# A change to a kernel

A Trainium2 kernel in raw Bass. Each change is traced through the code before it is run; then its result is given, and at the end why.

## The inputs

From the reference program:

~~~python
kernel_name = 'mk_audio_tower_d1_tok_audfeat256_r4_3b5fea'
~~~

The reference program's inputs, by name, type and shape:

~~~text
x: float32 [4, 750, 128]
L0_tok_kernel: float32 [3, 128, 64]
L0_tok_bias: float32 [64]
L0_tok_beta: float32 [64]
L0_tok_moving_mean: float32 [64]
L0_tok_moving_var: float32 [64]
L0_attn_Wqkv: float32 [64, 1536]
L0_attn_bqkv: float32 [1536]
L0_attn_W0: float32 [512, 64]
L0_attn_b0: float32 [64]
L0_ffn_w1s: float32 [255, 64]
L0_ffn_b1s: float32 [255]
L0_ffn_w2s: float32 [255, 64, 64]
L0_ffn_b2s: float32 [255, 64]
~~~

## The kernel

This version passes the check below. Parts that the changes do not touch are left out, as marked.

~~~python
from contextlib import ExitStack
import numpy as np
import concourse.bass as bass
from concourse import mybir
B, NIN, CIN = 4, 750, 128
TAPS, D = 3, 64
N = NIN - TAPS + 1
H = 8
NPAIR = H // 2
DEPTH = 8
NODES = 2 ** DEPTH - 1
LEAVES = 2 ** (DEPTH - 1)
P = 128
NT = -(-N // P)
START = [min(t * P, N - P) for t in range(NT)]
DUP = NT * P - N
CLASSES = (1, 2, 0)
CLASS_N = {0: 250, 1: 249, 2: 249}
CLASS_AT = {1: 0, 2: 249, 0: 498}
PSUM_AT = {1: 0, 2: 249, 0: 512}
PARTS = {1: (1, 2), 2: (0,)}
HALF = 125
KST = [CLASS_AT[c] + HALF * h for c in CLASSES for h in range(2)]
TOKEN0 = [3 * HALF * h + c for c in CLASSES for h in range(2)]
TT = B * NT
XP = 125
XB = NIN // XP
# ... lines 28 to 37 left out
G = 32
OVG = 96
STAT = LEAVES * G
SLOTS = STAT + OVG * G
ST_TILES, OV_TILES = STAT // P, OVG * G // P
F_TILES = ST_TILES + OV_TILES
C_ONE, C_H, C_ID = D, D + 1, 2 * D + 1
RW = C_ID + 1
# ... lines 46 to 54 left out
def tower(nc, x, k_tok, bias, beta, mean, var, Wqkv, bqkv, W0, b0, w1s, b1s, w2s, b2s, rows, hbuf, out):
    f32, f16, bf16, i32, u32 = (mybir.dt.float32, mybir.dt.float16, mybir.dt.bfloat16,
# ... lines 57 to 61 left out
    with ctx:
        def sb(name, shape, dt=f32):
            return ctx.enter_context(nc.sbuf_tensor(name, shape, dt))
        def sem(name):
            return ctx.enter_context(nc.semaphore(name))
        w7all = sb("w7", [P, (LEAVES + 1) * E1])
        w7 = w7all[:, 0:LEAVES * E1]
# ... lines 69 to 99 left out
        kk = sb("kk", [P, TAPS, D])
# ... lines 101 to 118 left out
        idh = sb("idh", [P, P], f16)
        tri = sb("tri", [P, P], bf16)
        tri_i = sb("tri_i", [P, P], bf16)
        ones = sb("ones", [P, P], bf16)
        sel = sb("sel", [P, 2])
        valid = sb("valid", [P, NT])
        nm = sb("nm", [P, 4, 2 * NT])
        sm = sb("sm", [P, 4, 2 * NT])
        at = sb("at", [P, 8, 2 * NT])
        ln1 = sb("ln1", [P, 2, 4, NT])
        ln2 = sb("ln2", [P, 4, NT])
        slot = sb("slot", [P, TT], i32)
        slf = sb("slf", [P, NT])
        beyond = sb("beyond", [P, NT, 3])
        leaf = sb("leaf", [P, 6])
        leaf16 = sb("leaf16", [P, 2, 6], f16)
        one16 = sb("one16", [P, 2], f16)
        ogi = sb("ogi", [P, 2], i32)
        (c_thr, c_jm, c_j32, c_last, c_new, c_cap, c_d0, c_d1, c_cnt, c_grp, c_on, c_dn, c_up, c_end, c_w, c_n1, c_a,
         c_mid, c_new0) = [slice(n, n + 1) for n in range(19)]
        col = sb("col", [P, 19])
        db = sb("db", [P, 2], bf16)
        pathb = sb("pathb", [P, LEAVES], bf16)
        pathr = sb("pathr", [P, LEAVES], bf16)
        pth = sb("pth", [P, 3, LEAVES])
        giota = sb("giota", [P, LEAVES])
        ind = sb("ind", [P, OVG], bf16)
        gw = sb("gw", [P, 4, DEPTH])
# ... lines 147 to 152 stand in the diff
        xs = va[:, 0:NX * 4 * RW].rearrange("p (r t c) -> p r t c", r=NX, t=4)
        z0 = NX * 4 * RW
        wy = va[:, z0:z0 + 2 * DEPTH * D].rearrange("p (r c) -> p r c", r=2)
        yv = va[:, z0 + 2 * DEPTH * D:z0 + 2 * DEPTH * D + 2 * DEPTH * E1].rearrange(
            "p (r h l o) -> p r h l o", r=2, h=2, o=E1)
        xsT = qk[:].rearrange("p j n -> p (j n)")[:, 0:3 * 512].rearrange("p (r c) -> p r c", r=3)
        NO = 12
        yo = pre[:, 0:NO * D].rearrange("p (r c) -> p r c", r=NO)
# ... lines 161 to 166 stand in the diff
        def banks(k):
            return k + 3 * max(0, k - ST_TILES)
        (s_par, s_w, s_bq, s_w0, s_w1, s_b1, s_tab, s_low, s_fill, s_id, s_segs) = [
            sem(n) for n in ("params_in", "wqkv_in", "bq_in", "w0_in", "w1_in",
                             "b1_in", "table_in", "low_table_in", "rows_filled", "consts_ready", "rows_written")]
        (s_sgn, s_xtp, s_xtc, s_cv, s_h, s_hn, s_sum, s_rs, s_xn, s_hi, s_xhl, s_xhp, s_xhT, s_wh, s_wq, s_bnb, s_kq,
         s_hb) = [sem(n) for n in (
            "signs", "x_blocks_T", "x_blocks_copied", "conv_done", "bn_scaled", "h_ready", "ln_sums", "ln_rstd", "ln_x",
            "x_hi", "x_lo", "xhat_T", "xhat_copied", "wq_hi", "wq_split", "bn_rows", "kq_ready", "h_plus_b0")]
        (s_full, s_fa, s_fd, s_score, s_exp, s_first, s_pf, s_max, s_qc, s_kc, s_lo, s_prod, s_mhi, s_ch, s_cl, s_cb) = [sem(n) for n in (
            "bank_filled", "bank_freed_by_act", "bank_freed_by_dve", "scores", "exps", "first_qk_out", "first_qk", "maxima", "qk_hi_q", "qk_hi_k", "qk_lo", "qk_prod",
            "vw0_hi", "bias_row_hi", "bias_row_lo", "bias_rows")]
        s_hw = [sem(f"h_rows_written{g}") for g in range(B)]
        s_hr = [sem(f"h_rows_in{b}") for b in range(B)]
        s_xin = [sem(f"x_in{b}") for b in range(B)]
        s_xsr = [sem(f"rows_in{r}") for r in range(NX)]
        s_outr = [sem(f"out_written{r}") for r in range(NO)]
        s_st = [sem(f"stacks_in{r}") for r in range(3)]
        (s_dd, s_ex, s_at, s_wyv, s_hy, s_h2, s_c2, s_ss2, s_xh2, s_mt, s_gelu) = [sem(n) for n in (
            "diag_shifted", "diag_exp", "at_ready", "av_weighted", "av_added", "h2_sums", "ln2_squares", "ln2_sumsq",
            "xhat2_ready", "leaf_of_token", "gelu_done")]
# ... lines 188 to 195 stand in the diff
            def link(ins):
                n[0] += 1
                ins.then_inc(s, 1)
                engine.wait_ge(s, n[0])
            return link
        NU = B * NPAIR
        AHEAD = 2
        LASTB = NU - NPAIR
        FIRST = [("xb", 2), ("xb", 3), ("cv", 1)]
        def fills(u, i):
            b, ph = u // NPAIR - 1, u % NPAIR
            f = []
            if 1 <= u <= NU and i < 3:
                f.append(("d", u - 1, i))
            if u + AHEAD < NU and 3 <= i <= 6:
                f.append(("q" if i < 5 else "k", u + AHEAD, 2 - i % 2))
            f += {(0, 2): [("wt", 0)], (0, 8): [("wm", 0)], (0, 10): [("wt", 1)], (1, 1): [("xh", 1)],
                  (1, 8): [("wm", 1)], (1, 10): [("wt", 2)], (1, 11): [("cv", 2)], (2, 8): [("wm", 2)], (2, 9): [("cb", 0)],
                  (2, 11): [("cv", 3)], (3, 8): [("xh", 2)], (3, 10): [("w1", 0)], (4, 6): [("xh", 3)]}.get((u, i), [])
            if 0 <= b < B - 1 and ph < 2 and i in (7, 9, 11):
                f.append(("yt", b, 3 * ph + (i - 7) // 2))
            if u == NU - 2:
                f += {4: [("yp", LASTB, 0)], 6: [("yp", LASTB, 1)], 8: [("yp", LASTB + 1, 0)],
                      10: [("yp", LASTB + 1, 1)]}.get(i, [])
            if u == NU - 1:
                f += {5: [("t", b, 0)], 6: [("t", b, 1)], 7: [("L", b, 0)], 8: [("L", b, 1)], 9: [("yp", u - 1, 0)],
                      10: [("A", b, 0)], 11: [("yp", u - 1, 1)]}.get(i, [])
# ... lines 223 to 272 left out
        def _(sp):
# ... lines 274 to 285 left out
            sp.dma_start(b0r[:], b0.partition_broadcast(P)).then_inc(s_b0, 16)
# ... lines 287 to 289 left out
            sp.dma_start(w1T[D:D + 1, 0:NODES], b1s.unsqueeze(0)).then_inc(s_b1, 16)
# ... lines 291 to 301 left out
            def h_in(b, groups):
# ... lines 303 to 305 left out
                for t in range(NT):
                    m = min(HALF, CLASS_N[CLASSES[t // 2]] - HALF * (t % 2))
                    r0 = b * N + TOKEN0[t]
                    sp.dma_start(xrow[0:m, b * NT + t, C_H:C_ID], hbuf[r0:r0 + 3 * m - 2:3, :]).then_inc(s_hr[b], 16)
            wv = w2s.rearrange("n d o -> d n o")
            for w in range(NU):
# ... lines 312 to 340 left out
                if w == 5:
                    sp.dma_start(rows.rearrange("(t p) c -> p t c", p=P),
                                 zrow[:].unsqueeze(1).to_broadcast([P, F_TILES, RW])).then_inc(s_fill, 16)
                if w == 7:
                    sp.dma_start(w7[0:D, :].rearrange("p (n o) -> p n o", o=E1)[:, :, 0:D],
                                 wv[:, LEAVES - 1:, :]).then_inc(s_tab, 16)
                    sp.wait_ge(s_z7, 1)
                    sp.dma_start(w7[D:D + 1, :].rearrange("p (n o) -> p n o", o=E1)[:, :, 0:D],
                                 b2s[LEAVES - 1:, :].unsqueeze(0)).then_inc(s_tab, 16)
            sp.wait_ge(s_score, 2 * NT * NU)
            tv = wlow.rearrange("p (e o) -> p e o", o=E1)[:, :, 0:D]
            bv = b2s.unsqueeze(0)
            for rows_, src in ((slice(0, D), wv), (slice(D, D + 1), bv)):
                if src is bv:
                    sp.wait_ge(s_zl, LOWZ)
# ... lines 356 to 364 left out
            def load_rows(k):
                if k >= NX:
                    for t in range(4 * (k - NX), 4 * (k - NX) + 4):
                        sp.wait_ge(s_outr[t % NO], 16 * (t // NO + 1))
                sp.dma_start(xs[:, k % NX], rv[:, 4 * k:4 * k + 4, :]).then_inc(s_xsr[k % NX], 16)
            for k in range(ST_TILES // 4):
                load_rows(k)
            sp.wait_ge(s_goff, 1)
            groups = sp.value_load(nact[0:1, 0:1], min_val=0, max_val=OVG)
            for k in range(ST_TILES // 4, F_TILES // 4):
                with sp.If(groups > 4 * (4 * k - ST_TILES)):
                    load_rows(k)
            for k in range(ST_TILES - NO, ST_TILES):
                sp.wait_ge(s_outr[k % NO], 16 * (k // NO + 1))
            for m in range(ST_TILES // 4, F_TILES // 4):
                with sp.If(groups > 4 * (4 * m - ST_TILES)):
                    for k in range(4 * m, 4 * m + 4):
                        sp.wait_ge(s_outr[k % NO], 16 * (k // NO + 1))
        @block.gpsimd
        def _(pool):
# ... lines 385 to 394 left out
            link(gp.tensor_scalar(bnp[:, 0:1], par[:, 3:4], BN_EPS, 1.0, ALU.add, ALU.mult))
            link(gp.tensor_tensor(bnp[:, 2:3], bnp[:, 0:1], half[0:D, 0:1], ALU.pow))
            link(gp.tensor_tensor(bnp[:, 1:2], par[:, 0:1], par[:, 2:3], ALU.subtract))
            link(gp.tensor_tensor(bnp[:, 1:2], bnp[:, 1:2], bnp[:, 2:3], ALU.mult))
            link(gp.tensor_tensor(bnp[:, 1:2], bnp[:, 1:2], par[:, 1:2], ALU.add))
            link(gp.tensor_scalar(bnp[:, 0:1], bnp[:, 2:3], 4.0, 0.0, ALU.mult, ALU.add))
            pool.sem_inc(s_bnp, 1)
# ... lines 402 to 428 left out
            link(gp.tensor_scalar(beyond[:, :, 2], valid[:], -float(BIG), float(BIG), ALU.mult, ALU.add))
            link(gp.memset(zrow[:, C_ID:C_ID + 1].bitcast(i32), BIG))
# ... lines 431 to 441 left out
            def h_bias(b):
                if b == 0:
                    pool.wait_ge(s_b0, 16)
                pool.wait_ge(s_hr[b], 16 * NT)
                hv = xrow[0:XP, b * NT:(b + 1) * NT, C_H:C_ID]
                gp.tensor_tensor(hv, hv, b0r[0:XP].unsqueeze(1).to_broadcast([XP, NT, D]), ALU.add).then_inc(s_hb, 1)
            def token_numbers():
                for t in range(TT):
                    b, j = divmod(t, NT)
                    gp.iota(xrow[:, t, C_ID:C_ID + 1].bitcast(i32), pattern=[[0, 1]], base=b * N + TOKEN0[j],
# ... lines 452 to 454 left out
                pool.sem_inc(s_z7, 1)
            def path_matrix():
                gp.iota(giota[:], pattern=[[1, LEAVES]], base=0, channel_multiplier=0,
# ... lines 458 to 461 left out
                link(gp.memset(col[:, c_w], float(LEAVES)))
                for lv in range(1, DEPTH):
                    link(gp.affine_select(out=col[:, c_w], in_=col[:, c_w], compare_op=ALU.is_ge,
                                          fill=float(LEAVES // 2 ** lv), base=2 ** lv - 2, pattern=[[0, 1]],
                                          channel_multiplier=-1))
                link(gp.tensor_tensor(col[:, c_a], col[:, c_n1], col[:, c_w], ALU.mult))
                link(gp.tensor_scalar(col[:, c_a], col[:, c_a], -float(LEAVES), 1.0, ALU.add, ALU.mult))
                link(gp.tensor_scalar(col[:, c_mid], col[:, c_w], 0.5, 0.0, ALU.mult, ALU.add))
                link(gp.tensor_tensor(col[:, c_mid], col[:, c_mid], col[:, c_a], ALU.add))
                link(gp.tensor_tensor(col[:, c_end], col[:, c_w], col[:, c_a], ALU.add))
                for n, (c, f) in enumerate(((c_a, -1.0), (c_mid, 2.0), (c_end, -1.0))):
                    link(gp.tensor_scalar(pth[:, n, :], giota[:], col[:, c], f, ALU.is_ge, ALU.mult))
                link(gp.tensor_tensor(pth[:, 0, :], pth[:, 0, :], pth[:, 1, :], ALU.add))
                link(gp.tensor_tensor(pth[:, 0, :], pth[:, 0, :], pth[:, 2, :], ALU.add))
                link(gp.affine_select(out=pathb[:], in_=pth[:, 0, :], compare_op=ALU.is_ge, fill=0.0, base=LEAVES - 2,
                                      pattern=[[0, LEAVES]], channel_multiplier=-1))
                link(gp.tensor_scalar(pathr[:], pathb[:], 0.5, 1.0, ALU.is_ge, ALU.mult))
# ... lines 479 to 481 left out
            def leaf_columns():
                pool.wait_ge(*freed["w1", 0])
                pool.wait_ge(s_b1, 16)
                link(gp.tensor_copy(w1_columns(w7, slice(0, LEAVES)), w1T[:, LEAVES - 1:NODES]))
                pool.sem_inc(s_wc, 1)
            def low_columns():
                for e0, lvs in LOW:
                    m, k = 2 ** lvs[-1], len(lvs)
                    for i, lv in enumerate(lvs):
                        n = 2 ** lv
                        last = gp.tensor_copy(
                            w1_columns(wlow, slice(e0 + i, e0 + m * k, k)).rearrange("p (n r) -> p n r", n=n),
                            w1T[:, n - 1:2 * n - 1].unsqueeze(2).to_broadcast([E1, n, m // n]))
                link(last)
# ... lines 496 to 506 left out
            def qk_prod(w):
# ... lines 508 to 511 left out
                gp.tensor_tensor(qk[:, w % 3, 0:N], q32[:, w % 2, 0:N], k32[:, w % 2, 0:N],
                                 ALU.mult).then_inc(s_prod, 1)
# ... lines 514 to 517 left out
            def add_heads(b, t):
# ... lines 519 to 522 left out
                hv = xrow[0:XP, k, C_H:C_ID]
# ... lines 524 to 527 left out
            def add_pair(w):
# ... lines 529 to 531 left out
                hv = xrow[0:XP, TT - NT:TT, C_H:C_ID]
# ... lines 533 to 536 left out
            def ln2_squares(b):
                pool.wait_ge(s_h2, b + 1)
                bt = slice(b * NT, (b + 1) * NT)
                link(gp.tensor_scalar(ln2[:, 2, :], ln2[:, 0, :], -1.0 / D, 0.0, ALU.mult, ALU.add))
                link(gp.tensor_tensor(cent[:, 0], xrow[:, bt, C_H:C_ID],
                                      ln2[:, 2, :].unsqueeze(2).to_broadcast([P, NT, D]), ALU.add))
                gp.tensor_tensor(sq[:], cent[:, 0], cent[:, 0], ALU.mult).then_inc(s_c2, 1)
            def ln2_rstd(b):
                pool.wait_ge(s_ss2, b + 1)
                link(gp.tensor_scalar(ln2[:, 2, :], ln2[:, 1, :], 1.0 / D, LN_EPS, ALU.mult, ALU.add))
                link(gp.tensor_tensor(ln2[:, 3, :], ln2[:, 2, :], half[:, 0:NT], ALU.pow))
            def ln2_x(b):
                bt = slice(b * NT, (b + 1) * NT)
                gp.tensor_tensor(xrow[:, bt, 0:D], cent[:, 0],
                                 ln2[:, 3, :].unsqueeze(2).to_broadcast([P, NT, D]), ALU.mult).then_inc(s_xh2, 1)
# ... lines 552 to 565 left out
            link(gp.memset(xrow[:, :, C_H:C_ID], 0.0))
# ... lines 567 to 584 left out
                if u == 3:
                    rstd1(3)
                    h_bias(0)
                    h_bias(1)
                if u == 4:
                    leaf_columns()
                if u == 7:
                    h_bias(2)
                    h_bias(3)
                if 0 <= b < B - 1 and ph < 2:
                    for t in range(3 * ph, 3 * ph + 3):
                        add_heads(b, t)
                if u == NU - 2:
                    add_pair(LASTB)
                if 0 <= b < B - 1 and ph == 2:
                    ln2_squares(b)
                if b >= 1 and ph == 3 and b < B - 1:
                    own_slots(b - 1)
                if NU - 2 <= u < NU:
                    add_pair(u - 1)
                if u == NU:
                    ln2_rstd(B - 1)
                    pool.sem_inc(s_rs2, 1)
            own_slots(B - 2)
            pool.wait_ge(s_zl, LOWZ)
            low_columns()
            own_slots(B - 1)
            outf = out.rearrange("b n o -> (b n) o")
# ... lines 613 to 618 stand in the diff
                                      bounds_check=T - 1, oob_is_err=False).then_inc(s_outr[k % NO], 16)
            for k in range(ST_TILES):
                rows_out(k)
            for m in range(ST_TILES // 4, F_TILES // 4):
                with pool.If(groups > 4 * (4 * m - ST_TILES)):
                    for k in range(4 * m, 4 * m + 4):
                        rows_out(k)
        @block.tensor
        def _(pe):
            mm = nc.tensor.matmul
            pe.wait_ge(s_id, 1)
            def take(f):
                if number[f] >= 2:
                    pe.wait_ge(*freed[order[number[f] - 2]])
                return zone(f)
            def x_blocks(b, z):
                pe.wait_ge(s_sgn, b + 1)
                xp = z[:, 0:384].bitcast(bf16).rearrange("p (j n) -> p j n", j=XB)
                for j in range(XB):
                    last = nc.tensor.transpose(xp[:, j, 0:XP], sgn[:, b * XB + j, :], idb[0:XP, 0:XP])
                return last
            def conv(g, z):
                pe.wait_ge(*(freed["xb", g] if g >= 2 else (s_xtc, 2)))
                if g == 0:
                    pe.wait_ge(s_kq, 1)
                for j, (xb, t) in enumerate(LN_GROUPS[g]):
                    for k in range(TAPS):
                        last = mm(z[:, j * D:(j + 1) * D], xT[:, xb, START[t] + k:START[t] + k + P], kq[:, k, :],
                                  start=(k == 0), stop=(k == TAPS - 1))
                return last
            def xhat_T(g, z):
                pe.wait_ge(s_xhl, g + 1)
                xp = z[:, 0:384].bitcast(f16)
                for j in range(NT):
                    last = nc.tensor.transpose(xp[:, j * P:(j + 1) * P], xhl[:, g % 2, j].rearrange("p a d -> p (a d)"),
                                               idh[:])
                return last
            pe.wait_ge(s_bnp, 1)
            for n in range(2):
                last = mm(Z[3][:, 512 + n * D:512 + (n + 1) * D], bnp[:, n:n + 1].to_broadcast([D, P]), idf[0:D, 0:D],
                          start=True, stop=True)
            last.then_inc(s_bnb, 1)
# ... lines 661 to 664 left out
            def project(kind, w, part, z):
# ... lines 666 to 668 left out
                for c in PARTS[part]:
                    r0, g = divmod(base + c, 3)
                    for a in range(2):
                        last = mm(z[:, PSUM_AT[c] % 512:PSUM_AT[c] % 512 + CLASS_N[c]],
                                  wq[:, a, g * H * D + j * P:g * H * D + (j + 1) * P],
                                  xhT[:, r0:r0 + CLASS_N[c]], start=(a == 0), stop=(a == 1))
                return last
            def diagonal(w, n):
# ... lines 677 to 680 left out
                for t in range(2 * n, 2 * n + 2):
                    last = mm(z[0:XP, t:t + NT + 1:NT], qk[:, w % 3, KST[t]:KST[t] + XP], sel[:],
                              start=True, stop=True)
                if n == 2:
                    last.then_inc(s_full, 1)
            def v_weights_T(g):
                z = take(("wt", g))
                for h in range(H):
                    last = nc.tensor.transpose(z[0:D, h * D:(h + 1) * D], wst[0:D, g * H * D + h:(g + 1) * H * D:H],
                                               idf[0:D, 0:D])
                last.then_inc(s_full, 1)
            def v_times_w0(g):
# ... lines 693 to 695 left out
                for h in range(H):
                    last = mm(z[:, h * D:(h + 1) * D], wvT[:, h].rearrange("p a c -> p (a c)"), w0n[:, h, :],
                              start=True, stop=True)
                last.then_inc(s_full, 1)
            def v_bias_w0():
                z = take(("cb", 0))
                pe.wait_ge(s_bq, 32)
                for h in range(H):
                    last = mm(z[0:3, h * D:(h + 1) * D], bqn[0:D, :, h], w0n[:, h, :], start=True, stop=True)
                last.then_inc(s_full, 1)
# ... lines 706 to 716 left out
            def pair_out(w, n):
# ... lines 718 to 720 left out
                for t in range(4 * n, min(4 * n + 4, NT)):
# ... lines 722 to 726 left out
                    last = mm(zt, pick[:, g, 0:XP], cb[:, js], start=False, stop=True)
                last.then_inc(s_full, 1)
# ... lines 729 to 734 left out
            def x2_T(b, n):
                z = take(("t", b, n))
                pe.wait_ge(s_xh2, b + 1)
                for t in range(3):
                    last = nc.tensor.transpose(z[0:E1, t * HALF:(t + 1) * HALF], xrow[0:XP, b * NT + 3 * n + t, 0:E1],
                                               idf[0:XP, 0:XP])
                last.then_inc(s_full, 1)
# ... lines 742 to 755 left out
            def group_prefix(b):
                z = take(("pf", b))
                pe.wait_ge(s_dg, b + 1)
                for n, m in enumerate((tri, tri_i, ones)):
                    mm(z[:, n:n + 1], m[:], db[:, 0:1], start=True, stop=False)
                    last = mm(z[:, n:n + 1], ones[:], db[:, 1:2], start=False, stop=True)
                last.then_inc(s_full, 1)
            def slots(b):
# ... lines 764 to 766 left out
                for t in range(NT):
# ... lines 768 to 770 left out
                    last = mm(zt[:, 0:2], Xt[:, ts], one16[:], start=False, stop=True)
                last.then_inc(s_full, 1)
            def scores(u, i):
# ... lines 774 to 782 left out
                for a in range(2):
                    for c0, c1 in ((0, 512), (512, N)):
                        last = mm(z[0:XP, c0:c1], kst[:, u % 3, a, hd, KST[t]:KST[t] + XP],
                                  qst[:, u % 3, hd, c0:c1], start=(a == 0), stop=(a == 1))
                last.then_inc(s_score, 1)
# ... lines 788 to 826 left out
            pe.wait_ge(s_bn, 1)
# ... lines 828 to 836 left out
            for f in FIRST:
                fill(f)
            for u in range(NU + NPAIR):
                for i in range(2 * NT):
                    if u < NU:
                        scores(u, i)
                    for f in fills(u, i):
                        fill(f)
            pe.wait_ge(*freed["sl", B - 1])
            mm(Z[3][0:32, 512:512 + OVG], ones[:, 0:32], ind[:], start=True, stop=True).then_inc(s_lam, 1)
            tv = wlow.rearrange("p (e o) -> p e o", o=E1)
            pe.wait_ge(s_tab, 16 * 2)
            pe.wait_ge(s_low, 16 * 2 * sum(2 ** (lvs[-1] - lv) for _, lvs in LOW for lv in lvs))
            pe.wait_ge(s_wc, 2)
            pe.wait_ge(s_zl, LOWZ + 1)
            def xs_T(m):
                pe.wait_ge(s_xsr[m % NX], 16 * (m // NX + 1))
                if m >= 2:
                    pe.wait_ge(s_xc, m - 1)
                for t in range(4):
                    last = nc.tensor.transpose(Z[0][0:D + 1, 512 * (m % 2) + t * P:512 * (m % 2) + (t + 1) * P],
                                               xs[:, m % NX, t, 0:D + 1], idf[:])
                last.then_inc(s_xp, 1)
            def tile_ready(k):
                if k % 4 == 0:
                    pe.wait_ge(s_xc, k // 4 + 1)
            def bank_ready(n):
                if n >= ST_TILES + NY:
# ... lines 865 to 870 stand in the diff
                y = y_bank(k)
                xk = xsT[:, k // 4 % 3, (k % 4) * P:(k % 4 + 1) * P]
                mm(y[:, 0], xk, tv[:, T03 + 4 * (k // 4):T03 + 4 * (k // 4) + 4, :], start=True, stop=True)
                mm(y[:, 1, 0:2], xk, tv[:, T45 + 2 * k:T45 + 2 * k + 2, :], start=True, stop=True)
                for g in range(2):
                    gs = slice(2 * G * g, 2 * G * (g + 1))
                    mm(y[gs, 1, 2], xk[:, gs], tv[:, T6 + 2 * k + g, :], start=True, stop=True)
                for g in range(4):
                    gs = slice(G * g, G * (g + 1))
                    last = mm(y[gs, 1, 3], xk[:, gs], w7[:, (4 * k + g) * E1:(4 * k + g + 1) * E1],
                              start=True, stop=True)
# ... lines 882 to 900 stand in the diff
                    mm(y[:, 0:4 * E1], xg, wlow[:, bass.ds(node(g, 4) * (4 * E1) + T03 * E1, 4 * E1)],
                       start=True, stop=True)
                    mm(y[:, 512:512 + 2 * E1], xg, wlow[:, bass.ds(node(g, 2) * (2 * E1) + T45 * E1, 2 * E1)],
                       start=True, stop=True)
                    mm(y[:, 512 + 2 * E1:512 + 3 * E1], xg, wlow[:, bass.ds(node(g, 1) * E1 + T6 * E1, E1)],
# ... lines 906 to 911 stand in the diff
            for k in range(ST_TILES):
                if k % 4 == 0 and k + 4 < ST_TILES:
                    xs_T(k // 4 + 1)
# ... lines 915 to 925 stand in the diff
            def x_copy(b, z):
                xp = z[:, 0:384].bitcast(bf16).rearrange("p (j n) -> p j n", j=XB)
                return sc_.copy(xT[:, b, :].rearrange("p (n j) -> p n j", j=XB),
                                xp[:, :, 0:XP].rearrange("p j n -> p n j"))
            act.dma_start(kk[:], k_tok.rearrange("t c o -> c t o")).then_inc(s_par, 16)
            for n, t in enumerate((bias, beta, mean, var)):
                act.dma_start(par[:, n:n + 1], t.unsqueeze(1)).then_inc(s_par, 16)
            def w_hi(g):
                if g == 0:
                    act.wait_ge(s_w, 32)
                gs = slice(g * H * D, (g + 1) * H * D)
                sc_.copy(wq[:, 0, gs].rearrange("p (h d) -> p h d", h=H),
                         wst[:, gs].rearrange("p (d h) -> p h d", h=H)).then_inc(s_wh, 1)
            def x_hi(b):
                act.wait_ge(s_xn, b + 1)
                if b >= 2:
                    act.wait_ge(*(full(("xh", b - 2)) if b > 2 else (s_xhp, 1)))
                sc_.copy(xhl[:, b % 2, :, 0, :], xn[:, b % 2]).then_inc(s_hi, 1)
            def xhat_copy(b, z):
                xp = z[:, 0:384].bitcast(f16)
                j = 0
                while j < NT:
                    xb, t = LN_GROUPS[b][j]
                    n = 1
                    while j + n < NT and LN_GROUPS[b][j + n] == (xb, t + n) and t + n < NT - 1:
                        n += 1
                    c0 = START[t]
                    c1 = min(c0 + n * P, START[-1]) if t < NT - 1 else N
                    last = sc_.copy(xhT[:, xb * N + c0:xb * N + c1], xp[:, j * P:j * P + c1 - c0])
                    j += n
                return last
            def qk_out(kind, w, part, z):
# ... lines 958 to 962 left out
                for c in PARTS[part]:
                    g = (base + c) % 3
                    bv = (bq8 if kind == "q" else bq)[:, g * NPAIR + j:g * NPAIR + j + 1]
                    last = sc_.activation(dst[:, CLASS_AT[c]:CLASS_AT[c] + CLASS_N[c]],
                                          z[:, PSUM_AT[c] % 512:PSUM_AT[c] % 512 + CLASS_N[c]], ACT.Identity, bias=bv,
                                          scale=D ** -0.5 if kind == "q" else 1.0)
                return last
# ... lines 970 to 973 left out
            def v_bias_rows():
                act.wait_ge(*full(("cb", 0)))
                sc_.copy(c32[:, 0, :], zone(("cb", 0))[0:3, 0:H * D]).then_inc(s_fa, 1)
                act.wait_ge(*freed["cb", 0])
                act.wait_ge(s_id, 2)
                sc_.copy(cb[0:3, :], c32[:, 0, :]).then_inc(s_ch, 1)
            def v_bias_low():
                act.wait_ge(s_cl, 1)
                sc_.copy(cb[32:35, :], c32[:, 1, :]).then_inc(s_cb, 1)
            def take(f):
# ... lines 984 to 995 left out
                elif kind == "wt":
                    if f[1]:
                        act.wait_ge(*full(("wm", f[1] - 1)))
                    sc_.copy(wvT, z[0:D, 0:H * D].rearrange("p (h c) -> p h c", h=H).unsqueeze(2).to_broadcast(
                        [D, H, 2, D])).then_inc(s_fa, 1)
                elif kind == "w1":
                    act.wait_ge(s_id, 2)
                    sc_.mul(w1T[0:D, NODES:256], idf[0:D, 0:1], 0.0)
                    sc_.copy(w1T[0:D, 0:NODES], z[0:D, 0:NODES]).then_inc(s_fa, 1)
                else:
# ... lines 1006 to 1008 left out
                    sc_.copy(xT2[:, TH * n:TH * n + TH], z[0:E1, 0:TH]).then_inc(s_fa, 1)
            def exps(u, i):
# ... lines 1011 to 1015 left out
                sc_.activation(z, z, ACT.Exp, bias=nm[0:XP, u % 4, i:i + 1],
                               accum_out=sm[0:XP, u % 4, i:i + 1]).then_inc(s_exp, 1)
            def diag_exp(w):
                act.wait_ge(s_dd, w + 1)
                av = at[0:XP, w % 8]
                sc_.activation(av, av, ACT.Exp).then_inc(s_ex, 1)
            def table_zeros():
                act.wait_ge(s_score, 2 * NT * NU)
                m = LOWN * E1 // LOWZ
                for n in range(LOWZ):
                    sc_.copy(wlow[D:P, n * m:(n + 1) * m], zrow[D:P, 0:1].to_broadcast([D, m])).then_inc(s_zl, 1)
                sc_.copy(xsT[D:P].rearrange("p r c -> p (r c)"), zrow[D:P, 0:1].to_broadcast([D, 1536])).then_inc(s_zl, 1)
            def vw0_hi(g):
                act.wait_ge(*full(("wm", g)))
                sc_.copy(mw[:, 0, g * H * D:(g + 1) * H * D], zone(("wm", g))[:, 0:H * D]).then_inc(s_mhi, 1)
            act.wait_ge(s_bnb, 1)
            sc_.copy(bn[:].rearrange("p a d -> p (a d)"), Z[3][:, 512:512 + 2 * D]).then_inc(s_bn, 1)
# ... lines 1033 to 1043 left out
            act.wait_ge(s_bq8, 1)
# ... lines 1045 to 1049 left out
            take(("xb", 3))
            for u in range(NU + NPAIR):
                for i in range(2 * NT):
                    if u < NU:
                        exps(u, i)
                    for f in act_takes(u, i):
                        take(f)
                    if u < 3 and i == 8:
                        vw0_hi(u)
                    if (u, i - 1) in NORMED:
                        x_hi(NORMED[u, i - 1])
                    if (u, i) == (3, 3):
                        v_bias_low()
                    if 1 <= u <= NU and i == 4:
                        diag_exp(u - 1)
                    if (u, i) == (NU, 4):
                        table_zeros()
            act.wait_ge(s_zl, LOWZ + 1)
            sc_.activation(warm[:], half[0:1, 0:1], ACT.Gelu)
            def xs_copy(m):
                act.wait_ge(s_xp, m + 1)
                if m >= 3:
                    act.wait_ge(s_y, banks(4 * (m - 2)))
                sc_.copy(xsT[0:D + 1, m % 3, :], Z[0][0:D + 1, 512 * (m % 2):512 * (m % 2) + 512]).then_inc(s_xc, 1)
            def gates(k, y):
                if k >= 4:
                    act.wait_ge(s_wy, k - 3)
                w = gw[:, k % 4].rearrange("p (h l) -> p h l", h=2)
# ... lines 1078 to 1089 stand in the diff
                with act.If(groups > 4 * (4 * m - ST_TILES)):
                    xs_copy(m)
                    for k in range(4 * m, 4 * m + 4):
                        if k >= ST_TILES + 2:
                            act.wait_ge(s_wy, k - 1)
                        for g in range(4):
                            act.wait_ge(s_y, banks(k) + g + 1)
                            sc_.copy(yv[g * G:(g + 1) * G, k % 2], y_bank(banks(k) + g)[0:G]).then_inc(s_yv, 1)
                        act.wait_ge(s_yv, 4 * (k - ST_TILES + 1))
                        gates(k, yv[:, k % 2])
        @block.vector
        def _(dve):
            v = nc.vector
            link = chain(dve, vs)
            def signs(b):
                dve.wait_ge(s_xin[b], 16)
                v.tensor_scalar(sgn[:, b * XB:(b + 1) * XB, :], xin[:, b * XB:(b + 1) * XB, :], 0.0, 0.5,
                                ALU.is_ge, ALU.subtract).then_inc(s_sgn, 1)
            signs(0)
            dve.wait_ge(s_par, 16 * 5)
            v.tensor_scalar(kq[:], kk[:], 0.0, 0.5, ALU.is_ge, ALU.subtract).then_inc(s_kq, 1)
            signs(1)
            def center(b, n, z):
                hv = hn[:, b]
                c, l = cent[:, b % 2], ln1[:, b % 2]
                if n == 0:
                    dve.wait_ge(*(full(("cv", b)) if b else (s_cv, 1)))
                    if b == 0:
                        dve.wait_ge(s_bn, 1)
                    cv = z[:, 0:NT * D].rearrange("p (t d) -> p t d", t=NT)
                    done = freed["cv", b] if b else (s_h, 1)
                    v.tensor_tensor(hv, cv, bn[:, 0:1, :].to_broadcast([P, NT, D]), ALU.mult).then_inc(done[0], 1)
                    dve.wait_ge(*done)
                elif n == 1:
                    v.tensor_tensor(hv, hv, bn[:, 1:2, :].to_broadcast([P, NT, D]), ALU.add).then_inc(s_hn, 1)
                    dve.wait_ge(s_hn, b + 1)
                elif n == 2:
                    link(v.tensor_reduce(l[:, 0, :], hv, X, ALU.add))
                    link(v.tensor_scalar(l[:, 0, :], l[:, 0, :], -1.0 / D, None, ALU.mult))
                elif n == 3:
                    link(v.tensor_tensor(c, hv, l[:, 0, :].unsqueeze(2).to_broadcast([P, NT, D]), ALU.add))
                elif n == 4:
                    link(v.tensor_tensor(sq[:], c, c, ALU.mult))
                else:
                    link(v.tensor_reduce(l[:, 1, :], sq[:], X, ALU.add))
                    v.tensor_scalar(l[:, 2, :], l[:, 1, :], 1.0 / D, LN_EPS, ALU.mult, ALU.add).then_inc(s_sum, 1)
# ... lines 1136 to 1144 left out
            def normalise(b):
# ... lines 1146 to 1149 left out
                v.tensor_tensor(xn[:, b % 2], cent[:, b % 2], l[:, 3, :].unsqueeze(2).to_broadcast([P, NT, D]),
                                ALU.mult).then_inc(s_xn, 1)
# ... lines 1152 to 1165 left out
            v.tensor_scalar(bq8[:], bq[:], D ** -0.5, None, ALU.mult).then_inc(s_bq8, 1)
# ... lines 1167 to 1186 left out
            def diag_weights(w):
# ... lines 1188 to 1190 left out
                v.tensor_tensor(at[0:XP, w % 8], at[0:XP, w % 8], sm[0:XP, w % 4], ALU.mult).then_inc(s_at, 1)
            def weigh_heads(b, t):
# ... lines 1193 to 1198 left out
                av = at[0:XP, w0:w0 + NPAIR, :].rearrange("p j (a t) -> p t j a", a=2)[:, t].unsqueeze(3).to_broadcast(
                    [XP, NPAIR, 2, D])
                v.tensor_tensor(prod[0:XP, k % 4].rearrange("p (j a o) -> p j a o", j=NPAIR, a=2),
                                zone(("yt", b, t))[0:XP].rearrange("p (j a o) -> p j a o", j=NPAIR, a=2),
                                av, ALU.mult).then_inc(s_wyv, 1)
                dve.wait_ge(s_wyv, k + 1)
                dve.sem_inc(s_fd, 1)
            def weigh_pair(w, n):
# ... lines 1207 to 1213 left out
                av = at[0:XP, w % 8].rearrange("p (a t) -> p t a", a=2)[:, ts].unsqueeze(3).to_broadcast([XP, m, 2, D])
                v.tensor_tensor(pair_prod[0:XP, w % 2, ts],
                                zone(("yp", w, n))[0:XP, 0:m * P].rearrange("p (t a o) -> p t a o", t=m, a=2),
                                av, ALU.mult).then_inc(s_wyv, 1)
                dve.wait_ge(s_wyv, k + 1)
                dve.sem_inc(s_fd, 1)
            def last_heads(w):
                hv = xrow[0:XP, TT - NT:TT, C_H:C_ID]
# ... lines 1222 to 1247 left out
            def leaf_ranks(b):
# ... lines 1249 to 1253 left out
                link(v.tensor_tensor_scan(Ct, ones[:, 0:1].to_broadcast([P, NIN]), mT, zrow[:, 0:1], ALU.mult, ALU.add))
            def leaf_counts(b):
                link(v.tensor_tensor(col[:, c_new0], col[:, c_cnt], Ct[:, NIN - 1:NIN], ALU.add))
                link(v.tensor_scalar(ogi[:, 0:1], col[:, c_new0], -1.0, float(G - 1), ALU.add, ALU.max))
# ... lines 1258 to 1263 left out
            def rank_of_token(b):
                v.tensor_tensor(Xt, Ct, mT, ALU.mult).then_inc(s_xt, 1)
                v.tensor_scalar(col[:, c_cap], col[:, c_grp], float(G), float(G + 1), ALU.mult, ALU.add)
                v.tensor_tensor(leaf[:, 1:2], col[:, c_jm], col[:, c_cnt], ALU.add)
                link(v.tensor_scalar(leaf[:, 2:3], col[:, c_cnt], -1.0, float(G + 1), ALU.mult, ALU.add))
# ... lines 1269 to 1271 left out
            def group_slots(b):
                dve.wait_ge(*full(("pf", b)))
                z = zone(("pf", b))
                link(v.tensor_scalar(col[:, c_new], z[:, 0:1], float(G), float(STAT + 1), ALU.mult, ALU.add))
# ... lines 1276 to 1279 left out
                v.scalar_tensor_tensor(ind[:], giota[:, 0:OVG], col[:, c_end], ind[:], ALU.is_ge, ALU.add)
# ... lines 1281 to 1288 left out
                link(v.tensor_scalar(col[:, c_up], col[:, c_dn], 0.0, leaf[:, 5:6], ALU.is_gt, ALU.mult))
                link(v.tensor_tensor(col[:, c_last], col[:, c_last], col[:, c_up], ALU.add))
            def slots(b):
# ... lines 1292 to 1296 left out
                link(v.tensor_tensor(e, slf[0:XP].unsqueeze(2).to_broadcast([XP, NT, 2]), z[:, :, 2:4], ALU.is_ge))
                link(v.tensor_tensor(e, e, z[:, :, 4:6], ALU.mult))
# ... lines 1299 to 1324 left out
            def ln2_sums(b):
                dve.wait_ge(s_hy, NT * (b + 1) if b < B - 1 else NT * b + NPAIR)
                bt = slice(b * NT, (b + 1) * NT)
                v.tensor_reduce(ln2[:, 0, :], xrow[:, bt, C_H:C_ID], X, ALU.add).then_inc(s_h2, 1)
# ... lines 1329 to 1331 left out
            def ln2_last():
                bt = slice((B - 1) * NT, TT)
                dve.wait_ge(s_h2, B)
                link(v.tensor_scalar(ln2[:, 2, :], ln2[:, 0, :], -1.0 / D, None, ALU.mult))
                link(v.tensor_tensor(cent[:, 0], xrow[:, bt, C_H:C_ID],
                                     ln2[:, 2, :].unsqueeze(2).to_broadcast([P, NT, D]), ALU.add))
                link(v.tensor_tensor(sq[:], cent[:, 0], cent[:, 0], ALU.mult))
                v.tensor_reduce(ln2[:, 1, :], sq[:], X, ALU.add).then_inc(s_ss2, 1)
            def ln2_last_x():
                bt = slice((B - 1) * NT, TT)
                dve.wait_ge(s_rs2, 1)
                v.tensor_tensor(xrow[:, bt, 0:D], cent[:, 0],
                                ln2[:, 3, :].unsqueeze(2).to_broadcast([P, NT, D]), ALU.mult).then_inc(s_xh2, 1)
# ... lines 1345 to 1361 left out
                        diag_weights(u - 1)
                    if 0 <= b < B - 1 and (ph, i) == (2, 9):
                        ln2_sums(b)
                    if 0 <= b < B - 1 and (ph, i) == (3, 1):
                        ln2_sumsq(b)
                    if 1 <= b < B - 1 and (ph, i) == (1, 1):
                        leaf_ranks(b - 1)
                    if 1 <= b < B - 1 and (ph, i) == (1, 3):
                        leaf_counts(b - 1)
                    if 1 <= b < B - 1 and (ph, i) == (1, 5):
                        rank_of_token(b - 1)
                    if (u, i) == (NU, 3):
                        leaf_ranks(B - 2)
                    if (u, i) == (NU, 4):
                        leaf_counts(B - 2)
                    if u == NU and i == 8:
                        last_heads(NU - 1)
                        ln2_sums(B - 1)
                        ln2_last()
                        rank_of_token(B - 2)
                    if u == NU and i == 9:
                        ln2_last_x()
                    if u == NU + 1 and i == 8:
                        leaf_ranks(B - 1)
                        leaf_counts(B - 1)
                        rank_of_token(B - 1)
            dve.wait_ge(s_lam, 1)
            lz = Z[3][0:1, 512:512 + OVG]
# ... lines 1390 to 1419 stand in the diff
                with dve.If(groups > 4 * (4 * m - ST_TILES)):
# ... lines 1421 to 1427 stand in the diff
def kernel(**inputs):
    import concourse.bacc as _bacc
    from concourse import mybir as _mybir
    from concourse.bass_utils import run_bass_kernel_spmd as _run
    nc = _bacc.Bacc("TRN2", target_bir_lowering=False, num_devices=1)
    arrays, args = {}, []
    for name in _INS:
        a = np.ascontiguousarray(inputs[name])
        arrays[f"in_{name}"] = a
        args.append(nc.dram_tensor(f"in_{name}", a.shape, _mybir.dt.from_np(a.dtype), kind="ExternalInput").ap())
    rows = nc.dram_tensor("sorted_rows", (SLOTS, RW), _mybir.dt.float32).ap()
    hbuf = nc.dram_tensor("h_rows", (B * N, D), _mybir.dt.float32).ap()
    out = nc.dram_tensor("out_0", (B, N, D), _mybir.dt.float32, kind="ExternalOutput").ap()
    tower(nc, *args, rows, hbuf, out)
    r = _run(nc, [arrays], core_ids=[0])
    return r.results[0]["out_0"]
~~~

## The check

Each version is built for the chip and then run in the instruction-level simulator with its race detector on. The run must end, and the outputs must be finite and agree with the reference within bounds. A version can fail by a data race, a semaphore race, a deadlock, NaN or inf, wrong values, a read of memory that it has not written, or a refusal by the build. The simulator fills memory that was never written with NaN and refuses most reads of bytes that still belong to an earlier tile. The race detector takes semaphore waits and drains, with what follows from them, as order. Queue order serves between TensorE's matmuls and transposes, except in the row-tile case below; on another engine it does not order a compute instruction's write after an earlier compute instruction's read, whatever the distance. It also counts as data races, when nothing orders them, two engines on one PSUM bank and 32-partition quadrant, reads included; two matmuls from different row tiles of one tiling mode into one bank and quadrant; and two Pool instructions in which different Q7 cores both read or both write the same 16 partitions, the cores being counted from each operand's start partition. A wait on an engine's compute instruction covers its earlier compute instructions. Most reads of SBUF or PSUM bytes last written under another tensor's name are refused, padding included.

## Change 1, to the kernel above

~~~diff
--- before.py
+++ after.py
@@ -147,6 +147,7 @@
         warm = sb("warm", [1, 1])
         lamf = sb("lamf", [1, OVG])
         lami = sb("lami", [1, OVG // 2], i32)
+        lam4 = sb("lam4", [1, OVG // 4], i32)
         lamq = sb("lamq", [1, OVG], i32)
         nact = sb("nact", [1, 1], i32)
         NX = 6
@@ -161,6 +162,7 @@
         Z = [ctx.enter_context(nc.psum_tensor(f"Z{i}", [P, 1024], f32)) for i in range(4)]
         E = [Z[3][:, 0:512], Z[3][:, 512:1024]]
         NY = 3
+        AW = 2
         def y_bank(n):
             return Z[1 + n % NY][:].rearrange("p (h c) -> p h c", h=2)[:, :, 0:4 * E1].rearrange(
                 "p h (l o) -> p h l o", o=E1)
@@ -188,8 +190,8 @@
         (s_path, s_thr, s_dg, s_vn, s_xt, s_lam, s_goff, s_slot, s_rs2, s_wc) = [sem(n) for n in (
             "path_matrix", "path_thresholds", "new_groups", "group_slots", "slot_terms", "group_leaf", "group_offsets",
             "slots", "ln2_rstd", "w1_columns")]
-        (s_b0, s_bnp, s_bn, s_bq8, s_z7, s_zl, s_abs, s_xp, s_xc, s_y, s_yv, s_wy, s_sl, s_yo) = [sem(n) for n in (
-            "b0_in", "bn_by_feature", "bn_ready", "q_bias_ready", "w7_zeros", "low_zeros", "gate_abs", "xs_T", "xsT_copied", "y_ready", "y_moved", "weighted", "levels_summed", "rows_out")]
+        (s_b0, s_bnp, s_bn, s_bq8, s_z7, s_zl, s_abs, s_xp, s_xc, s_y, s_yv, s_wa, s_wy, s_sl, s_yo) = [sem(n) for n in (
+            "b0_in", "bn_by_feature", "bn_ready", "q_bias_ready", "w7_zeros", "low_zeros", "gate_abs", "xs_T", "xsT_copied", "y_ready", "y_moved", "weighted_by_act", "weighted", "levels_summed", "rows_out")]
         vs, ps_, as_ = sem("vector_step"), sem("pool_step"), sem("scalar_step")
         def chain(engine, s):
             n = [0]
@@ -613,6 +615,9 @@
             pool.wait_ge(s_goff, 1)
             groups = pool.value_load(nact[0:1, 0:1], min_val=0, max_val=OVG)
             def rows_out(k):
+                pool.wait_ge(s_sl, k + 1)
+                o = yo[:, k % NO, :]
+                gp.tensor_tensor(o, o, xs[:, (k // 4) % NX, k % 4, C_H:C_ID], ALU.add).then_inc(s_yo, 1)
                 pool.wait_ge(s_yo, k + 1)
                 ids = xs[:, (k // 4) % NX, k % 4, C_ID:C_ID + 1]
                 gp.indirect_dma_start(outf, bass.IndirectOffsetOnAxis(ids.bitcast(u32), 0), yo[:, k % NO, :], None,
@@ -865,6 +870,7 @@
                     pe.wait_ge(s_yv, n - NY - ST_TILES + 1)
                 elif n >= NY:
                     pe.wait_ge(s_wy, n - NY + 1)
+                    pe.wait_ge(s_wa, n - NY + 1)
             def tile_products(k):
                 tile_ready(k)
                 bank_ready(k)
@@ -882,19 +888,14 @@
                 last.then_inc(s_y, 1)
             def load_leaves(k):
                 kk = k - ST_TILES
-                return [nc.tensor.value_load(lami[0:1, 2 * kk + i:2 * kk + i + 1], min_val=0,
-                                             max_val=LEAVES * LEAVES - 1) for i in range(2)]
-            def overflow_products(k, pairs):
+                return nc.tensor.value_load(lam4[0:1, kk:kk + 1], min_val=0, max_val=LEAVES ** 4 - 1)
+            def overflow_products(k, leaves):
                 following = None
                 def node(g, sh):
-                    if g % 2:
-                        return pairs[g // 2] >> (7 + sh)
-                    return (pairs[g // 2] >> sh) & (LEAVES - 1 >> sh)
+                    return (leaves >> (7 * g + sh)) & (LEAVES - 1 >> sh)
                 tile_ready(k)
                 xk = xsT[:, k // 4 % 3, (k % 4) * P:(k % 4 + 1) * P]
                 for g in range(4):
-                    if g == 2 and k % 4 < 3:
-                        following = load_leaves(k + 1)
                     bank_ready(banks(k) + g)
                     y = Z[1 + (banks(k) + g) % NY][0:G, :]
                     xg = xk[:, G * g:G * (g + 1)]
@@ -906,6 +907,8 @@
                        start=True, stop=True)
                     mm(y[:, 512 + 3 * E1:512 + 4 * E1], xg, w7all[:, bass.ds(node(g, 0) * E1, E1)],
                        start=True, stop=True).then_inc(s_y, 1)
+                    if g == 0 and k % 4 < 3:
+                        following = load_leaves(k + 1)
                 return following
             pe.wait_ge(s_goff, 1)
             xs_T(0)
@@ -915,11 +918,11 @@
                 tile_products(k)
             groups = pe.value_load(nact[0:1, 0:1], min_val=0, max_val=OVG)
             for m in range(ST_TILES // 4, F_TILES // 4):
+                leaves = load_leaves(4 * m)
                 with pe.If(groups > 4 * (4 * m - ST_TILES)):
                     xs_T(m)
-                    pairs = load_leaves(4 * m)
                     for k in range(4 * m, 4 * m + 4):
-                        pairs = overflow_products(k, pairs)
+                        leaves = overflow_products(k, leaves)
         @block.scalar
         def _(act):
             sc_ = nc.scalar
@@ -1078,12 +1081,22 @@
                 sc_.activation(w, y[:, :, :, D], ACT.Abs).then_inc(s_abs, 1)
                 act.wait_ge(s_abs, k + 1)
                 sc_.activation(w, w, ACT.Gelu).then_inc(s_gelu, 1)
+            def weigh_first(k):
+                act.wait_ge(s_gelu, k + 1)
+                if k >= 2:
+                    act.wait_ge(s_sl, k - 1)
+                y = y_bank(k)
+                for n in range(AW):
+                    last = sc_.activation(wy[:, k % 2, n * D:(n + 1) * D], y[:, 0, n, 0:D], ACT.Copy,
+                                          scale=gw[:, k % 4, n:n + 1])
+                last.then_inc(s_wa, 1)
             xs_copy(0)
             for k in range(ST_TILES):
                 if k % 4 == 0 and k + 4 < ST_TILES:
                     xs_copy(k // 4 + 1)
                 act.wait_ge(s_y, k + 1)
                 gates(k, y_bank(k))
+                weigh_first(k)
             act.wait_ge(s_goff, 1)
             groups = act.value_load(nact[0:1, 0:1], min_val=0, max_val=OVG)
             for m in range(ST_TILES // 4, F_TILES // 4):
@@ -1390,30 +1403,30 @@
             link(v.tensor_copy(lamq[:], lz))
             link(v.tensor_scalar(lamq[:], lamq[:], LEAVES - 1, None, ALU.bitwise_and))
             link(v.tensor_copy(lamf[:], lamq[:]))
-            v.scalar_tensor_tensor(lami[:], lamf[:, 1::2], float(LEAVES), lamf[:, 0::2], ALU.mult,
-                                   ALU.add).then_inc(s_goff, 1)
+            link(v.scalar_tensor_tensor(lami[:], lamf[:, 1::2], float(LEAVES), lamf[:, 0::2], ALU.mult, ALU.add))
+            link(v.tensor_scalar(lam4[:], lami[:, 1::2], 14, None, ALU.logical_shift_left))
+            v.tensor_tensor(lam4[:], lam4[:], lami[:, 0::2], ALU.bitwise_or).then_inc(s_goff, 1)
             def weigh(k):
                 dve.wait_ge(s_gelu, k + 1)
-                y = y_bank(k) if k < ST_TILES else yv[:, k % 2]
-                v.tensor_tensor(wy[:, k % 2].rearrange("p (h l o) -> p h l o", h=2, o=D), y[:, :, :, 0:D],
-                                gw[:, k % 4].rearrange("p (h l) -> p h l", h=2).unsqueeze(3).to_broadcast([P, 2, 4, D]),
-                                ALU.mult).then_inc(s_wy, 1)
+                w = wy[:, k % 2].rearrange("p (h l o) -> p h l o", h=2, o=D)
+                gv = gw[:, k % 4].rearrange("p (h l) -> p h l", h=2).unsqueeze(3).to_broadcast([P, 2, 4, D])
+                if k >= ST_TILES:
+                    v.tensor_tensor(w, yv[:, k % 2, :, :, 0:D], gv, ALU.mult).then_inc(s_wy, 1)
+                    return
+                y = y_bank(k)
+                v.tensor_tensor(w[:, 0, AW:4], y[:, 0, AW:4, 0:D], gv[:, 0, AW:4], ALU.mult)
+                v.tensor_tensor(w[:, 1], y[:, 1, :, 0:D], gv[:, 1], ALU.mult).then_inc(s_wy, 1)
             def sum_levels(k):
                 if k >= NO:
                     dve.wait_ge(s_outr[k % NO], 16 * (k // NO))
                 dve.wait_ge(s_wy, k + 1)
+                if k < ST_TILES:
+                    dve.wait_ge(s_wa, k + 1)
                 v.tensor_reduce(yo[:, k % NO, :], wy[:, k % 2].rearrange("p (l o) -> p o l", o=D), X,
                                 ALU.add).then_inc(s_sl, 1)
-            def add_residual(k):
-                dve.wait_ge(s_sl, k + 1)
-                o = yo[:, k % NO, :]
-                v.tensor_tensor(o, o, xs[:, (k // 4) % NX, k % 4, C_H:C_ID], ALU.add).then_inc(s_yo, 1)
             for k in range(ST_TILES):
                 weigh(k)
-                if k >= 1:
-                    add_residual(k - 1)
                 sum_levels(k)
-            add_residual(ST_TILES - 1)
             dve.wait_ge(s_goff, 1)
             groups = dve.value_load(nact[0:1, 0:1], min_val=0, max_val=OVG)
             for m in range(ST_TILES // 4, F_TILES // 4):
@@ -1421,7 +1434,6 @@
                     for k in range(4 * m, 4 * m + 4):
                         weigh(k)
                         sum_levels(k)
-                        add_residual(k)
 _INS = ["x", "L0_tok_kernel", "L0_tok_bias", "L0_tok_beta", "L0_tok_moving_mean", "L0_tok_moving_var",
         "L0_attn_Wqkv", "L0_attn_bqkv", "L0_attn_W0", "L0_attn_b0", "L0_ffn_w1s", "L0_ffn_b1s",
         "L0_ffn_w2s", "L0_ffn_b2s"]
~~~

### Trace

1. Hunks in order.
- New SBUF tile `lam4`, [1, 24] i32.
- New constant `AW = 2`.
- New semaphore `s_wa`.
- Pool `rows_out` gains the residual add on `yo` and `xs`, incrementing `s_yo`.
- PE `bank_ready` also waits on `s_wa`.
- PE loads one packed word per overflow tile from `lam4`, `node` unpacks it, and the next load moves to after g == 0. The first load of each m moves before the `If`.
- ACT gains `weigh_first`, which reads PSUM banks of `Z[1..3]`, writes `wy` and increments `s_wa`.
- DVE builds `lam4`, splits `weigh` in two for the stationary tiles, waits on `s_wa` in `sum_levels`, and loses `add_residual`.

2. `lam4` size and content. OVG = 96, so `lami` has 48 words and `lam4` 24. `F_TILES - ST_TILES` is 96*32/128 = 24, so kk runs 0 to 23 and fits. `lami` holds lam[2i+1]*128 + lam[2i], at most 16383. Shifted by 14 and or-ed with the even entry, a word holds four 7-bit fields, below 2^28 = `LEAVES ** 4`. The two bitwise operations act on i32 operands, and the Trainium skill states that bit-vector operations keep raw bits on the 32-bit lane. Each step is linked, and the last increments `s_goff`. The bytes are written before PE's `pe.wait_ge(s_goff, 1)`. Growth is 96 bytes, so no space sum is needed.

3. Unpacking. `node(g, sh)` is `(leaves >> (7 * g + sh)) & (LEAVES - 1 >> sh)`. For g = 3, sh = 0 the shift is 21 and the mask 127. For g = 1, sh = 4 the shift is 11 and the mask 7. Both select the intended field, and the masks bound the offsets as the old even-g form did. `following` is a separate value, so g = 1 to 3 still use the old `leaves`. At k % 4 == 3 it is None, and the next m reloads outside the `If`. Closed.

4. Residual move to Pool. Can `rows_out(0)` add before the sum? `pool.wait_ge(s_sl, k + 1)` precedes it. `xs` is ready because the sum follows the products, which follow the transposes PE started only after `s_xsr`. The indirect DMA waits on `s_yo`, which now has only Pool increments in order. `yo[k % NO]` is rewritten only after `s_outr[k % NO]`, and `xs` is reloaded only after the same writes; those DMAs follow the Pool add. No PSUM operand reaches Pool. Closed.

5. Waits lost with `add_residual`. Its `dve.wait_ge(s_sl, k + 1)` also ordered later writes of `wy` after earlier reads. Now does `weigh(2)`, writing `wy[:, 0]`, follow the read by `sum_levels(0)`? In between, `sum_levels(1)` waits `s_wy >= 2`, raised by `weigh(1)`, which stands after `sum_levels(0)` on DVE. A wait on an engine's compute instruction covers its earlier compute instructions, so the read has finished. The same holds at k = 17 with `s_wy >= 17`.

6. ACT's writes of `wy`. `weigh_first(2)` waits `s_sl >= 1`, so `sum_levels(0)` has finished. ACT writes columns 0 to 2*D of the row, and DVE writes levels 2, 3 and the second half, so bytes are disjoint. `sum_levels(k)` waits both `s_wy` and `s_wa` at k + 1 before reducing. The last tile gives `s_wa` = ST_TILES, and overflow tiles do not wait for more on DVE.

7. `gw` reuse. `gates(4)` rewrites `gw[:, 0]`, which `weigh_first(0)` read on the same queue. It waits `s_wy >= 1` for DVE's read. For ACT's own read, `gates(1)` to `gates(3)` each wait `s_abs`, on instructions later than `weigh_first(0)`, so that read is covered.

8. PE's reuse of the banks. For NY <= n < ST_TILES + NY, `bank_ready` waits `s_wy` and `s_wa` at n - NY + 1. At n = 3 both are 1: DVE and ACT have finished with `Z[1]`. At n = ST_TILES + 2 the value is ST_TILES, the final count. PE's write against both readers is ordered.

9. The two readers against each other. `Z[1 + n % NY]` is [P, 1024] f32, 4096 bytes per partition, hence two 2 KiB banks. `y_bank` rearranges it with h = 2, so h = 0 is the first bank; its four levels occupy 4*65 = 260 of 512 words.
   ACT: `sc_.activation(wy[:, k % 2, n * D:(n + 1) * D], y[:, 0, n, 0:D], ACT.Copy, ...)` for n = 0, 1 reads bank h = 0 on all 128 partitions.
   DVE: `v.tensor_tensor(w[:, 0, AW:4], y[:, 0, AW:4, 0:D], gv[:, 0, AW:4], ALU.mult)` reads levels 2 and 3 of the same bank h = 0 on the same partitions.
   Is anything ordering these two?

10. For k = 0, ACT waits `s_gelu >= 1` and then issues its two reads. DVE's `weigh(0)` waits the same `s_gelu >= 1` and issues its read. Neither waits for the other: `s_wa` is waited by DVE only in `sum_levels`, after `weigh`, and ACT has no `s_wy` wait here before `gates(4)`. `weigh_first(k)` waits `s_sl >= k - 1`, which concerns tile k - 2. So the reads of bank h = 0 of `Z[1]` are unordered, and both are released by the same event. A middle trip, k = 10 on `Z[2]`, has the same pair: ACT has `s_gelu >= 11` and `s_sl >= 9`, DVE has `s_gelu >= 11`. The disjoint columns do not help, since the Trainium skill on PSUM says collisions go by bank and 32-partition quadrant, and that a ScalarE read against a VectorE read is included. Before the change ACT's last touch of the bank was the `Abs`, finished before `s_gelu`.

11. Later tiles. In overflow tiles DVE reads `yv` in SBUF, and only ACT copies from PSUM, so the conflict belongs to the stationary loop. DVE's second instruction reads bank h = 1, which ACT does not touch after the gates.

12. Weighing. Packing, `wy`, `gw`, `yo` and the PE reuse hold by the waits above. The split at `AW = 2` puts ACT and DVE on one PSUM bank and all four quadrants with no order between them, from the first tile onward. The check counts this as a data race, and it is present on every schedule because no chain of waits joins the two reads. The forecast is a data race as the first failure.

Verdict before the run: it fails with a data race (chance of passing: 4 in 100).

### Result

The version failed with a data race.

~~~text
PsumBankConflict: PSUM bank conflict (core 0): Activation READ(Z1) and the earlier DVE READ(Z1) both use PSUM bank 2, partitions 0-31, and nothing orders them: the earlier instruction is DVE instruction #490 and engine Activation is only synchronized with DVE instructions through #489.
Prior Instruction I-11422 : DVE TensorTensor wait:S[gelu_done]>=1 out=[dt.float32@va_set+3248:[[6016, 128], [1, 128]]] in=[dt.float32@Z1_set+130:[[1024, 128], [65, 2], [1, 64]], dt.float32@gw_set+2:[[32, 128], [1, 2], [0, 64]]] op=AluOpType.mult 
Current Instruction I-9593 : ACT Activation wait:S[gelu_done]>=1 out=[dt.float32@va_set+3120:[[6016, 128], [1, 64]]] in=[dt.float32@Z1_set:[[1024, 128], [1, 64]], 0, dt.float32@gw_set:[[32, 128], [1, 1]], 0] func=ActivationFunctionType.Copy 
~~~

## Trying a fix

Steps 9 and 10 already found it. The message's bank 2 is the h = 0 half of `Z1`; DVE #490, reading from `Z1_set+130`, is the `AW:4` product, and the ACT Copy reads level 0 there. Both wait only `gelu_done` >= 1. The repair can order those reads: DVE can take bank h = 1 first and then wait `s_wa`.

~~~diff
--- before.py
+++ after.py
@@ -1415,6 +1415,7 @@
                     return
                 y = y_bank(k)
-                v.tensor_tensor(w[:, 0, AW:4], y[:, 0, AW:4, 0:D], gv[:, 0, AW:4], ALU.mult)
-                v.tensor_tensor(w[:, 1], y[:, 1, :, 0:D], gv[:, 1], ALU.mult).then_inc(s_wy, 1)
+                v.tensor_tensor(w[:, 1], y[:, 1, :, 0:D], gv[:, 1], ALU.mult)
+                dve.wait_ge(s_wa, k + 1)
+                v.tensor_tensor(w[:, 0, AW:4], y[:, 0, AW:4, 0:D], gv[:, 0, AW:4], ALU.mult).then_inc(s_wy, 1)
             def sum_levels(k):
                 if k >= NO:
~~~

The wait on `s_wa` at k + 1 puts both ACT reads before DVE's read of bank h = 0, while the first DVE product touches only h = 1. `s_wy` now rises on the later product and still covers both. No cycle arises: `weigh_first(k)` needs `s_sl` >= k - 1, from a sum that DVE issued earlier. Counts and space stay as they were. What remains is a fault in the packed leaf words or Pool's residual add, hidden so far by the early stop. Chance of passing: 88 in 100.

The patched version passed the check.

The run confirms that the wait on `s_wa` orders the two reads; it was a simulator run, and the patched version was not run on a chip. The patch cures the fault and keeps `AW = 2`. It gives up the overlap on bank h = 0, while DVE's h = 1 product may still overlap ACT's reads. The `s_wa` waits in `sum_levels` and `bank_ready` are now redundant, since `s_wy` follows `s_wa`.

## Why change 1 failed

Before the change DVE alone weighed a stationary tile, and ACT's last read of its banks ended before `s_gelu` rose. The split put two readers behind that one signal.

A run on a chip could go wrong as well: the PSUM page of the Trainium skill says ScalarE read with VectorE read on one bank and quadrant raises `PSUM_COLLISION`, disjoint columns included, and that colliding readers mostly get wrong data. That applies where the reads overlap in time.

The trace in hindsight. The forecast was right, with the right cause. Steps 9 and 10 decided it: the shared h = 0 bank, then the common `s_gelu` release with no wait between the two reads.

Step 7 also holds after the patch: `gates(k, y_bank(k))` still comes before `weigh_first(k)`, and `s_wy` now rises on the later DVE product and so covers both of DVE's reads of `gw`.

The patched version keeps the packing, the Pool residual add and the `s_wa` waits, and its pass supports steps 2 to 8 for the simulator; the packed leaf words are unpacked and used only where an overflow branch is taken, and the printed output does not show how many were. No second fault showed.

To carry over. When work on one PSUM tile is split between two of TensorE, ScalarE and VectorE, check that the cut falls on a 2 KiB bank or quadrant boundary, or that a semaphore orders the two; disjoint columns of one bank do not separate even two reads.
